# A change to a kernel

A Trainium2 kernel in raw Bass. Each change is traced through the code before it is run; then its result is given, and at the end why.

## The inputs

The reference program's inputs, by name, type and shape:

~~~text
L0_attn_hidden_states: float32 [4, 512, 256]
L0_attn_conv_w: float32 [8192, 1, 4]
L0_attn_w_qkv: float32 [256, 8192]
L0_attn_w_z: float32 [256, 4096]
L0_attn_w_b: float32 [256, 32]
L0_attn_w_a: float32 [256, 32]
L0_attn_w_out: float32 [4096, 256]
L0_attn_dt_bias: float32 [32]
L0_attn_A_log: float32 [32]
L0_attn_norm_w: float32 [128]
L0_ffn_router_weight: float32 [64, 256]
L0_ffn_e_bias: float32 [64]
L0_ffn_w_gate: float32 [64, 256, 88]
L0_ffn_w_up: float32 [64, 256, 88]
L0_ffn_w_down: float32 [64, 88, 256]
L0_ffn_sh_gate: float32 [256, 88]
L0_ffn_sh_up: float32 [256, 88]
L0_ffn_sh_down: float32 [88, 256]
L1_attn_qkv_w: float32 [256, 768]
L1_attn_qkv_b: float32 [768]
L1_attn_out_w: float32 [256, 256]
L1_attn_out_b: float32 [256]
L1_ffn_router_w: float32 [8, 256]
L1_ffn_w1: float32 [8, 256, 128]
L1_ffn_w2: float32 [8, 256, 128]
L1_ffn_w3: float32 [8, 128, 256]
~~~

## The kernel

This version passes the check below. Parts that the changes do not touch are left out, as marked.

~~~python
import numpy as np
import concourse.bass as bass
from concourse import mybir
from contextlib import ExitStack, contextmanager
F32 = mybir.dt.float32
I32 = mybir.dt.int32
U32 = mybir.dt.uint32
BF16 = mybir.dt.bfloat16
F32R = mybir.dt.float32r
ALU = mybir.AluOpType
ACT = mybir.ActivationFunctionType
AX = mybir.AxisListType
P = 128
B, S, D = 4, 512, 256
KT = D // P
NT = B * S // P
NC = S // P
HV, HK = 32, 16
TAPS = 4
NE, NG, TOPG, TOPK, CAP = 64, 8, 4, 8, 128
EPG = NE // NG
FE = 88
ROUTE_SCALE = 2.5
G_FLOOR = -200.0
EARLY = NT
UNITS = EARLY + NE
# ... lines 27 to 29 left out
def heads_loop(nc, name, engine, count, first=0):
# ... lines 31 to 39 left out
class Chain:
    def __init__(self, eng, sem, start=0):
        self.eng, self.sem, self.n = eng, sem, start
# ... lines 43 to 46 left out
    def wait(self):
        self.eng.wait_ge(self.sem, self.n)
# ... lines 49 to 58 left out
def layernorm_and_gates(nc, A, R, adram, xnbuf, xbuf, routes):
    beta, gamma, ngamma, gtot = (R["gates"][:, k, :, :] for k in range(4))
    slot_u, put_u, ident, xnS = R["slot_u"], R["put_u"], R["ident"], R["xnS"]
    x = R["acc"][:, :, :, :].rearrange("p b c d -> p (b c) d")
    with ExitStack() as ctx:
        sb = lambda n, s, d=F32: ctx.enter_context(nc.sbuf_tensor("p1_" + n, s, d))
        sem = lambda n: ctx.enter_context(nc.semaphore("p1_" + n))
# ... lines 66 to 86 left out
        sp = sb("sp", [P, NT, HV])
# ... lines 88 to 93 left out
        gs = sb("gs", [P, NT, NG])
# ... lines 95 to 111 left out
        ps = [ctx.enter_context(nc.psum_tensor(f"p1_ps{i}", [P, 512], F32)) for i in range(6)]
        place2 = ctx.enter_context(nc.psum_tensor("p1_place2", [P, 1024], F32))
        x_loaded = [sem(f"x_loaded{b}") for b in range(B)]
        consts_loaded, consts_made = sem("consts_loaded"), sem("consts_made")
        normed, transposed, evacuated = sem("normed"), sem("transposed"), sem("evacuated")
        projected, bar_ready, scored = sem("projected"), sem("bar_ready"), sem("scored")
        z_ready, exp_ready, halves_ready, inverted = sem("z_ready"), sem("exp_ready"), sem("halves_ready"), sem("inverted")
        a_ready, a_turned, aT_copied, stored = sem("a_ready"), sem("a_turned"), sem("aT_copied"), sem("stored")
        g_ready, cums, gammas = sem("g_ready"), sem("cums"), sem("gammas")
        sel_ready, placed, coded, best_ready = sem("sel_ready"), sem("placed"), sem("coded"), sem("best_ready")
        zero_set, zeroed = sem("zero_set"), sem("zeroed")
        dve_step, pool_step = sem("dve_step"), sem("pool_step")
# ... lines 124 to 127 left out
        def _(sp_):
            for b in range(B):
                sp_.dma_start(x[:, four(b), :], tiles(A["x"])[:, four(b), :]).then_inc(x_loaded[b], 16)
# ... lines 131 to 139 left out
            for b in range(B):
                sp_.wait_ge(normed, b + 1)
                sp_.dma_start(tiles(xnbuf)[:, four(b), :], xn[:, four(b), :]).then_inc(stored, 16)
# ... lines 143 to 149 left out
            sp_.wait_ge(zeroed, 16 * (UNITS - EARLY) // 4)
        @block.tensor
        def _(pe):
# ... lines 153 to 188 left out
            pe.matmul(ps[0][:, :], triu[:, :], gf, start=True, stop=True).then_inc(cums, 1)
            pe.matmul(ps[1][:, :], ones[:, :], gf, start=True, stop=True).then_inc(cums, 1)
# ... lines 191 to 197 left out
        def _(act):
            def evacuate(b):
                for kt in range(KT):
                    q = b * KT + kt
                    act.wait_ge(transposed, q + 1)
                    act.activation(xnT[:, kt, b * S:(b + 1) * S], ps[q % 2][:, :], ACT.Copy).then_inc(evacuated, 1)
            def gates(b):
                act.wait_ge(projected, b + 1)
                part = ps[2 + b][:, :].rearrange("p (i n) -> p i n", i=4)
                act.activation(bar[:, four(b), :], part[:, :, HV:2 * HV], ACT.Copy).then_inc(bar_ready, 1)
# ... lines 208 to 223 left out
            act.activation(gamma, ps[0][:, :].rearrange("p (i h) -> p i h", i=NT), ACT.Exp).then_inc(gammas, 1)
            act.wait_ge(cums, 2)
            act.activation(gtot, ps[1][:, :].rearrange("p (i h) -> p i h", i=NT), ACT.Exp).then_inc(gammas, 1)
            act.wait_ge(a_turned, 1)
            for c in range(NC):
                act.activation(aT[:, c, :, :], ps[2 + c][0:HV, :].rearrange("h (b t) -> h b t", b=B), ACT.Copy).then_inc(aT_copied, 1)
# ... lines 230 to 352 left out
PLACES = tuple(range(16))
KEYS, QUERIES, EX_IN, KEYS_T, VALUES0_T, VALUES1_T, PRODUCTS0, PRODUCTS1, EX_GATE, QUERIES_T, Z0, VALUES1, VALUES0, EX_UP, EX_DOWN, Z1 = PLACES
# ... lines 355 to 364 left out
FRONT = dict(filled=SLOTS, drained=SLOTS - 2, conv=4, hist=1, silu=2, silu_v1=1, kss=1, vsc=1, s_ready=1, scan=2, diag=2, rho=1, atp=4,
# ... lines 366 to 375 left out
def heads_and_experts(nc, A, R, adram, xnbuf, xbuf, ybuf):
    xnS, ident, acc, put_u = R["xnS"], R["ident"], R["acc"], R["put_u"]
    with ExitStack() as ctx:
        sb = lambda n, s, d=F32: ctx.enter_context(nc.sbuf_tensor("p2_" + n, s, d))
        sem = lambda n: ctx.enter_context(nc.semaphore("p2_" + n))
# ... lines 381 to 383 left out
        cw = sb("cw", [P, 4, TAPS])
# ... lines 385 to 424 left out
        wgu = [sb(f"wgu{p}", [P, KT, 2, FE]) for p in range(2)]
        wd = [sb(f"wd{p}", [FE, D]) for p in range(2)]
# ... lines 427 to 431 left out
        psum = lambda n, k: ctx.enter_context(nc.psum_tensor("p2_" + n, [P, 512 * k], F32))
# ... lines 433 to 437 left out
        s = {n: sem(n) for n in PER}
        s |= {(n, p): sem(f"{n}{p}") for n in PER_DMA for p in range(2)}
        scattered = [sem(f"scattered{p}") for p in range(2)]
        tail_in = [sem(f"tail_in{k}") for k in range(TAIL_BUFS)]
        tail = {n: sem("tail_" + n) for n in ("turned", "xT", "gu", "gs", "h", "down", "y")}
        w_in, w_high, w_split, cw_in, wo_in, wo_ready, gk_ready = (sem(n) for n in ("w_in", "w_high", "w_split", "cw_in", "wo_in", "wo_ready", "gk_ready"))
        dstep, const_in, init, init2 = sem("dstep"), sem("const_in"), sem("init"), sem("init2")
        def wait(eng, name, kh, c, n, ago=0):
            eng.wait_ge(s[name], kh * (NC * PER[name]) + (c + AHEAD - ago) * PER[name] + n)
        def wait_place(eng, name, kh, c, f, ago=0):
            wait(eng, name, kh, c + (f in LATE), f + 1, ago)
        def wait_dma(eng, name, kh, c, ago=0):
# ... lines 450 to 463 left out
        def gate(kind, c, b, v):
# ... lines 465 to 471 left out
        def wait_drained(eng, kh, c, f, ago=0):
# ... lines 473 to 485 left out
        with nc.Block() as block:
            @block.sync
            def _(sp):
                sp.dma_start(normw[:, :], A["norm_w"]).then_inc(const_in, 16)
                sp.dma_start(masks[:, :, :], A["masks"]).then_inc(const_in, 16)
                sp.dma_start(identc[:, :], A["identc"]).then_inc(const_in, 16)
# ... lines 492 to 494 left out
                for n in FRONT:
                    sp.sem_inc(s[n], AHEAD * PER[n])
                for n in BACK:
                    sp.sem_inc(s[n], (AHEAD - 1) * PER[n])
                for n in OUTER:
                    sp.sem_inc(s[n], (AHEAD - 2) * PER[n])
                sp.sem_inc(wo_ready, 1)
                sp.sem_inc(gk_ready, 2)
                for n in PER_DMA:
                    for p in range(2):
                        sp.sem_inc(s[n, p], 2 * PER_DMA[n])
            @block.vector
            def _(dve):
# ... lines 508 to 510 left out
                dve.tensor_copy(identr[:, :, :], ident[:, :].unsqueeze(1).to_broadcast([P, B, P])).then_inc(init, 1)
                dve.wait_ge(init, 10)
                dve.wait_ge(w_in, 32)
                dve.tensor_copy(cw[:, :, :], cw_raw[:, :, :]).then_inc(cw_in, 1)
# ... lines 515 to 528 left out
        def _(sp):
            FIRST = EARLY // NC
            def step(kh, c, early):
# ... lines 532 to 534 left out
                             adram[bass.ds(2 * kh, 2), c, :].partition_broadcast(P)).then_inc(s["ab_in", p], 16)
                wait_place(sp, "filled", kh, c, EX_DOWN, ago=2)
                if early:
                    n = kh * NC + c
# ... lines 539 to 546 stand in the diff
                            sp.wait_ge(scattered[k], EARLY // 2 * TOPK * 16)
                    sp.dma_start(xe[p][:, :], xbuf[bass.ds(kh * (NC * CAP) + c * CAP, CAP), :]).then_inc(s["ex_in", p], 16)
                    sp.dma_start(wgu[p][:, :, :, :].rearrange("p k u n -> p (k u n)"), A["w_gu"][bass.ds(kh * NC + c - EARLY, 1), :, :].rearrange("o p n -> (o p) n")).then_inc(s["ex_in", p], 16)
                    sp.dma_start(wd[p][:, :], A["w_down"][bass.ds(kh * NC + c - EARLY, 1), :, :].rearrange("o p n -> (o p) n")).then_inc(s["ex_in", p], 16)
# ... lines 551 to 554 left out
                if c == 1:
                    wait(sp, "outp", kh, 0, 1, ago=1)
                    sp.dma_start(wout[:, :, :], A["w_out"][bass.ds(kh, 1), :, :].rearrange("o p n -> (o p) n").rearrange("p (k n) -> p k n", k=2)).then_inc(wo_in, 16)
# ... lines 558 to 565 left out
            for j in range(TAIL):
                x_, gu_, d_ = tail_buffers(j)
                k, unit = j % TAIL_BUFS, STEPS + j
                if j >= TAIL_BUFS:
                    sp.wait_ge(tail["down"], j - TAIL_BUFS + 1)
                elif j < 2:
                    wait_place(sp, "filled", HK, j - 2, EX_DOWN)
                else:
                    wait(sp, "o", HK, -2, 2)
                sp.dma_start(x_, xbuf[unit * CAP:(unit + 1) * CAP, :]).then_inc(tail_in[k], 16)
                sp.dma_start(gu_.rearrange("p k u n -> p (k u n)"), A["w_gu"][unit - EARLY, :, :]).then_inc(tail_in[k], 16)
# ... lines 577 to 582 stand in the diff
                    wait(pe, "atp", kh, step, 2 * (before - PRODUCTS0) + 2)
                else:
                    wait(pe, "drained", kh, step, ACT_PLACES.index(before) + 1)
            def project(kh, c, ty):
                f = CHANNELS[ty]
                slot_free(kh, c, f)
                if c == 0:
                    pe.wait_ge(w_split, kh * 3 + ty // 2 + 1)
# ... lines 591 to 597 stand in the diff
                if batches[0] % 2 == 0:
                    slot_free(kh, c, f)
                    if c == 0:
                        pe.wait_ge(w_split, kh * 3 + 3)
                for b in batches:
                    for n, (kt, wp, xp) in enumerate(PARTS):
                        m = pe.matmul(psF[f % 2][:, (b % 2) * 2 * P:(b % 2 + 1) * 2 * P], xnS[:, xp, kt, b * S + c * P:b * S + (c + 1) * P], w_hl[:, wp, kt, 4 * P:6 * P],
                                      start=(n == 0), stop=(n == len(PARTS) - 1))
                if batches[-1] % 2:
                    m.then_inc(s["filled"], 1)
            def turn(kh, c, f, src, made, n):
                slot_free(kh, c + (f in LATE), f)
                wait(pe, made, kh, c, n)
                for b in range(B):
                    m = pe.transpose(psF[f % 2][:, b * P:(b + 1) * P], src(b), ident[:, :])
                m.then_inc(s["filled"], 1)
            def products(kh, c, half):
                f = PRODUCTS[half]
                slot_free(kh, c, f)
                wait(pe, "silu", kh, c, 2)
# ... lines 618 to 624 stand in the diff
                if l == 1:
                    wait(pe, "tt", kh, c, 1, ago=2)
                pe.nop(nofuse=True)
                for n in range(2 * B):
# ... lines 629 to 632 left out
            def level_y(kh, c, l):
                wait(pe, "xs", kh, c, l)
# ... lines 635 to 676 left out
            def keys_state(kh, c):
                if c == 0:
                    pe.sem_inc(s["ks"], PER["ks"])
# ... lines 680 to 685 left out
            def queries_state(kh, c, v):
                if c == 0:
                    pe.sem_inc(s["qs"], 1)
                    return
                if v == 0:
                    wait(pe, "acc", kh, c, 1, ago=1)
# ... lines 692 to 705 left out
            def within(kh, c):
                if c == 0:
                    wait(pe, "acc", kh, c, 1, ago=1)
# ... lines 709 to 715 left out
            def state_update(kh, c):
                if c == -1:
                    pe.sem_inc(s["su"], PER["su"])
# ... lines 719 to 724 left out
            def turn_out(kh, c):
                for v in range(2):
                    wait(pe, "on", kh, c, v + 1)
                    for b in range(B):
                        m = pe.transpose(psO[v][:, b * P:(b + 1) * P], O1[:, v, b, :], ident[:, :])
# ... lines 730 to 735 left out
                    for v in range(2):
                        m = pe.matmul(psOO[:, b * D:(b + 1) * D], ont[:, v, b, :], wout[:, v, :], start=(v == 0), stop=(v == 1))
                if batches[-1] == B - 1:
                    m.then_inc(s["outp"], 1)
# ... lines 740 to 745 stand in the diff
                        m = pe.transpose(psF[f % 2][:, kt * P:(kt + 1) * P], xe[p][:, kt * P:(kt + 1) * P], ident[:, :])
                elif f in (EX_GATE, EX_UP):
                    if f == EX_GATE:
                        wait_drained(pe, kh, c, EX_IN)
                    for kt in range(KT):
                        m = pe.matmul(psF[f % 2][0:FE, 0:P], wgu[p][:, kt, (EX_GATE, EX_UP).index(f), :], xeT[:, kt, :], start=(kt == 0), stop=(kt == KT - 1))
                else:
                    wait(pe, "hh", kh, c, 1)
                    m = pe.matmul(psF[f % 2][:, 0:D], hb[:, :], wd[p][:, :], start=True, stop=True)
                m.then_inc(s["filled"], 1)
            def step(kh, c):
# ... lines 757 to 775 left out
                turn(kh, c, QUERIES_T, lambda b: kq[c % 2][:, b, Q_, :], "silu", 2)
# ... lines 777 to 799 left out
            def tail_stage(j):
                if j < TAIL:
                    pe.wait_ge(tail_in[j % TAIL_BUFS], 48 * (j // TAIL_BUFS + 1))
                    if j >= 2:
                        pe.wait_ge(tail["xT"], j - 1)
# ... lines 805 to 811 left out
                if 0 <= j - 1 < TAIL:
                    i = j - 1
                    pe.wait_ge(tail["xT"], i + 1)
# ... lines 815 to 819 left out
                if 0 <= j - 2 < TAIL:
# ... lines 821 to 826 left out
                    pe.matmul(tail_down(i), tail_h[i % 2], tail_buffers(i)[2], start=True, stop=True).then_inc(tail["down"], 1)
            slot_free(HK, 0, KEYS)
            slot_free(HK, 0, QUERIES)
            pe.sem_inc(s["filled"], 4)
# ... lines 831 to 854 left out
        def _(act):
            def evacuate(kh, c, ty):
                f = CHANNELS[ty]
                wait(act, "filled", kh, c, f + 1)
                wait(act, "hist", kh, c, 1, ago=1)
                act.activation(xr[:, ty, :, TAPS - 1:], b4(psF[f % 2][:, :]), ACT.Copy)
                if ty >= 2:
                    wait_place(act, "filled", kh, c, VALUES_T[ty - 2], ago=1)
                act.activation(y[:, ty, :, :], b4(psF[f % 2][:, :]), ACT.Copy, scale=cw[:, ty, TAPS - 1:TAPS]).then_inc(s["drained"], 1)
            def silu(kh, c, ty):
                wait(act, "conv", kh, c, CONV_AT[ty])
                if ty < 2:
                    wait(act, "ks" if ty == K_ else "qs", kh, c, 2, ago=2)
                    wait(act, "filled", kh, c, PRODUCTS1 + 1, ago=2)
# ... lines 869 to 871 left out
                act.activation(dst, y[:, ty, :, :], ACT.Silu).then_inc(s[made], 1)
            def silu_z(kh, c, half):
                f = Z1 if half else Z0
                wait(act, "filled", kh, c, f + 1)
                wait(act, "og", kh, c, 2, ago=2)
                act.activation(zs[c % 2][:, :, 2 * half:2 * half + 2, :], psF[f % 2][:, :].rearrange("p (b v t) -> p v b t", b=2, v=2), ACT.Silu).then_inc(s["drained"], 1)
            def squares(kh, c, u):
                p, f = c % 2, (KEYS_T, QUERIES_T)[u]
                wait(act, "filled", kh, c, f + 1)
# ... lines 881 to 885 left out
            def keys_copy(kh, c):
                wait(act, "su", kh, c, 2, ago=2)
                act.activation(ktok[c % 2][:, :, :], b4(psF[KEYS_T % 2][:, :]), ACT.Copy).then_inc(s["drained"], 1)
            def compact(kh, c):
# ... lines 890 to 892 left out
                for q in range(4):
                    act.activation(heads(ATc[quad(q), :, :, :]), heads(ATP[c % 2][quad(q), :, :, 0, quad(q)]), ACT.Copy).then_inc(s["compact"], 1)
            def values(kh, c, v):
                f = VALUES_T[v]
                wait_place(act, "filled", kh, c, f)
# ... lines 898 to 902 left out
            def inverse_copy(kh, c, l):
# ... lines 904 to 911 left out
                act.activation(dst, src, ACT.Copy).then_inc(s["xs" if l < 5 else "join_xs"], 1)
            def queries(kh, c, v):
                if c == 0:
                    act.sem_inc(s["qg"], 1)
# ... lines 916 to 921 left out
            def w_copy(kh, c):
                for v in range(2):
# ... lines 924 to 926 left out
                    act.activation(Ws[:, v, :, :], b4(psS[v][:, :]), ACT.Copy).then_inc(s["wsb"], 1)
# ... lines 928 to 933 left out
            def out_turned(kh, c, v):
# ... lines 935 to 937 left out
                act.activation(ont[:, v, :, :], b4(psO[v][:, :]), ACT.Copy).then_inc(s["ont"], 1)
            def store_expert(kh, c):
                wait_drained(act, kh, c, EX_DOWN)
                act.dma_start(ybuf[bass.ds(kh * (NC * CAP) + c * CAP, CAP), :], ye[c % 2][:, :]).then_inc(s["y_out", c % 2], 16)
            def expert(kh, c, f):
                wait_place(act, "filled", kh, c, f)
                if f == EX_IN:
                    wait(act, "filled", kh, c, EX_UP + 1, ago=1)
# ... lines 946 to 955 left out
            def halves(kh, c):
                wait(act, "dd", kh, c, 5)
                wait(act, "join_mm", kh, c, 4, ago=1)
                for q in range(2):
                    act.activation(heads(D64[quad(q), :, :, quad(q)]), heads(Dc[0][quad(q), :, :, :]), ACT.Copy).then_inc(s["d64"], 1)
            def level5(kh, c):
# ... lines 962 to 964 left out
                act.activation(heads(T[quad(0), :, :, quad(1)]), part(0), ACT.Copy, scale=-1.0).then_inc(s["t5"], 1)
                act.activation(heads(T[quad(2), :, :, quad(3)]), part(2), ACT.Copy, scale=-1.0).then_inc(s["t5"], 1)
                act.activation(heads(D64[quad(1), :, :, quad(0)]), part(1), ACT.Copy, scale=-1.0).then_inc(s["t5"], 1)
# ... lines 968 to 1018 left out
            wait(act, "filled", HK, 0, KEYS_T + 1)
            wait(act, "hist", HK, 0, 1, ago=1)
            act.sem_inc(s["drained"], 4)
            def tail_stage(j):
                if j < TAIL:
# ... lines 1024 to 1028 left out
                    act.activation(tail_xT[j % 2], tail_ps(j)[:, 0:D].rearrange("p (k t) -> p k t", k=KT), ACT.Copy).then_inc(tail["xT"], 1)
                if 0 <= j - 1 < TAIL:
# ... lines 1031 to 1034 left out
                    act.activation(tail_gs[i % 2], tail_ps(i)[0:FE, D:D + P], ACT.Silu).then_inc(tail["gs"], 1)
                if 0 <= j - 2 < TAIL:
                    i, p = j - 2, j % 2
                    act.wait_ge(tail["down"], i + 1)
                    act.wait_ge(s["y_out", p], (STEPS // 2 + 2 + i // 2) * 16)
                    act.activation(ye[p][:, :], tail_down(i), ACT.Copy).then_inc(tail["y"], 1)
                    act.wait_ge(tail["y"], i + 1)
                    act.dma_start(ybuf[(STEPS + i) * CAP:(STEPS + i + 1) * CAP, :], ye[p][:, :]).then_inc(s["y_out", p], 16)
# ... lines 1043 to 1066 left out
        def _(dve):
# ... lines 1068 to 1107 left out
            def decayed_products(kh, c, half):
                f = PRODUCTS[half]
                wait(dve, "filled", kh, c, f + 1)
# ... lines 1111 to 1139 left out
            def residual(kh, c, v):
                if c == 0:
                    dve.sem_inc(s["r"], 1)
# ... lines 1143 to 1160 left out
            def new_state(kh, c, v):
                if c == -1:
                    dve.sem_inc(s["st"], 1)
# ... lines 1164 to 1172 left out
            def row_scales(kh, c, front=True):
                x, r_, tmp, mxh = (sm[:, k, :, :] for k in range(4))
                p = c % 2
                if front:
                    wait_drained(dve, kh, c, QUERIES_T)
# ... lines 1178 to 1187 left out
            def gather_out(kh, c):
                wait(dve, "outp", kh, c, 1)
                a = acc[:, :, c % NC, :]
                dve.tensor_tensor(a, a, psOO[:, :].rearrange("p (b n) -> p b n", b=B), ALU.add).then_inc(s["acc"], 1)
            def step(kh, c):
# ... lines 1193 to 1210 left out
                if c == NC - 1:
                    dve.wait_ge(w_in, kh * 32 + 64)
                    wait(dve, "filled", kh, c, QUERIES + 1)
# ... lines 1214 to 1228 left out
                if c == NC - 1:
                    dve.tensor_copy(cw[:, :, :], cw_raw[:, :, :]).then_inc(cw_in, 1)
                    high_part(dve, 1)
                level(kh, c, 4)
                if c == NC - 1:
                    wait(dve, "filled", kh, c, Z1 + 1)
# ... lines 1235 to 1242 left out
            def tail_hidden(j):
                dve.wait_ge(tail["gs"], j + 1)
                if j >= 2:
                    dve.wait_ge(tail["down"], j - 1)
                else:
                    wait(dve, "w", HK, -2, 2)
                dve.tensor_tensor(tail_h[j % 2], tail_gs[j % 2], tail_ps(j)[0:FE, D + P:D + 2 * P], ALU.mult).then_inc(tail["h"], 1)
# ... lines 1250 to 1266 left out
        def _(pool):
# ... lines 1268 to 1279 left out
            def rho_w(kh, c):
                if c == -1:
                    pool.sem_inc(s["wr"], PER["wr"])
# ... lines 1283 to 1288 left out
            def state_decay(kh, c):
                if c <= 0:
                    pool.sem_inc(s["decayed"], PER["decayed"])
# ... lines 1292 to 1311 left out
            def scatter(kh, c, choices):
                if choices[0] == 0:
                    wait_dma(pool, "ex_in", kh, c)
# ... lines 1315 to 1317 left out
            def step(kh, c, early=False):
# ... lines 1319 to 1340 left out
                wait(pool, "filled", kh, c, EX_DOWN + 1, ago=1)
# ... lines 1342 to 1355 left out
            for kh in range(EARLY // NC):
                for c in range(NC):
                    step(kh, c, True)
            with heads_loop(nc, "heads_pool", mybir.EngineType.Pool, HK, first=EARLY // NC) as (kh, announce):
# ... lines 1360 to 1363 left out
            for v in range(2):
                gated(HK, -1, v)
            normed(HK, -1)
NH1, DH1, E1, F1 = 32, 8, 8, 128
# ... lines 1368 to 1376 stand in the diff
SLOT_ROWS = ((0, 6, 6, 4, 6, 4, 0, 2), (0, 4, 6, 4, 6, 4, 0, 2), (0, 4, 6, 4, 6, 4, 0, 0), (0,) * E1)
def rows_until(c, e):
    return B * TOPK + sum(sum(SLOT_ROWS[i]) for i in range(c)) + sum(SLOT_ROWS[c][:e]) + BIAS_ROWS * min(c + 1, NC - 1)
def combine_and_layer1(nc, A, R, routes, xnbuf, ybuf, wdram, out):
    ident, acc, slot_u = R["ident"], R["acc"], R["slot_u"]
    with ExitStack() as ctx:
        sb = lambda n, s, d=F32: ctx.enter_context(nc.sbuf_tensor("p3_" + n, s, d))
        sem = lambda n: ctx.enter_context(nc.semaphore("p3_" + n))
        kept = sb("kept", [P, ROUTES])
        code = kept[:, 0:NT * NE].rearrange("p (i e) -> p i e", i=NT)
        weight = kept[:, NT * NE:2 * NT * NE].rearrange("p (i e) -> p i e", i=NT)
        best = kept[:, 2 * NT * NE:].rearrange("p (i k) -> p i k", i=NT)
# ... lines 1389 to 1395 stand in the diff
        outb = sb("outb", [P, D])
        rt = sb("rt", [P, KT, E1])
        w1 = sb("w1", [P, E1, KT, F1])
        w2 = sb("w2", [P, E1, KT, F1])
# ... lines 1400 to 1406 left out
        xnt = [sb(f"xnt{p}", [P, KT, B, P]) for p in range(2)]
        lgs = sb("lgs", [P, B, E1])
# ... lines 1409 to 1411 left out
        gap = sb("gap", [P, B])
# ... lines 1413 to 1416 left out
        cwT = sb("cwT", [E1 * B, P])
        wbc = sb("wbc", [P, E1, B, P])
        qkv = sb("qkv", [P, B, 3 * D])
        rot = sb("rot", [P, B - 1, 2 * D])
        prod = sb("prod", [P, B, D])
# ... lines 1422 to 1426 left out
        gs = [sb(f"gs{p}", [F1, B, P]) for p in range(2)]
        h = [sb(f"h{p}", [F1, B, P]) for p in range(2)]
        psum = lambda n, k: ctx.enter_context(nc.psum_tensor("p3_" + n, [P, 512 * k], F32))
        psM, psD = psum("psM", 2), psum("psD", 2)
# ... lines 1431 to 1440 stand in the diff
        scale = float(DH1) ** -0.5
        def wait(eng, name, c, n, ago=0):
            value = (c - ago) * PER3[name] + n + FIRST3.get(name, 0)
            if value > 0:
                eng.wait_ge(s[name], value)
        def bt(ap):
            return ap.rearrange("p (b t) -> p b t", b=B)
        def bn(ap):
            return ap.rearrange("p (b n) -> p b n", b=B)
# ... lines 1450 to 1455 stand in the diff
                             (iota8[:, :], A["iota"][0:E1].partition_broadcast(P))):
                sp.dma_start(dst, src).then_inc(w_in, 16)
# ... lines 1458 to 1466 stand in the diff
                wait(sp, "wd_st", c, 16)
                for i, (e0, e1) in enumerate(SPREAD):
# ... lines 1469 to 1477 stand in the diff
            wait(sp, "x2", NC - 1, 1)
            sp.dma_start(o_t[NC - 1, :, :, :], acc[:, :, NC - 1, :]).then_inc(s["stored"], 16)
            sp.wait_ge(s["stored"], 16 * NC)
        @block.gpsimd
        def _(pool):
            issued = [0]
            def gathers(until):
                for n in range(issued[0], min(until, ROWS)):
                    c, k, b = n // (TOPK * B), n // B % TOPK, n % B
                    if n >= RING:
                        pool.wait_ge(s["combined"], n - RING + 1)
                    pool.indirect_dma_start(out=ring[n % RING][:, :], out_offset=None, in_=ybuf,
                                            in_offset=bass.IndirectOffsetOnAxis(ap=slot_u[:, b * NC + c, k:k + 1], axis=0)).then_inc(g_in[n % RING // 2], 16)
                issued[0] = max(issued[0], min(until, ROWS))
            def weighted(c, e):
                wait(pool, "gs", c, e + 1)
                pool.wait_ge(wbc_in[[e0 <= e < e1 for e0, e1 in SPREAD].index(True)], 16 * (c + 1))
                pool.tensor_tensor(gs[e % 2][:, :, :], gs[e % 2][:, :, :], wbc[:, e, :, :], ALU.mult).then_inc(s["gw"], 1)
            def out_bias(c):
                wait(pool, "xn1", c, 1)
                a_ = acc[:, :, c, :]
                pool.tensor_tensor(a_, a_, outb[:, :].unsqueeze(1).to_broadcast([P, B, D]), ALU.add).then_inc(s["ob"], 1)
            gathers(B * TOPK + RING)
# ... lines 1501 to 1505 left out
                        out_bias(c)
                    gathers(rows_until(c, e) + RING)
            for r in range(RING // 2):
# ... lines 1509 to 1514 stand in the diff
                        wait(pe, free, c, e - 1)
                    else:
                        wait(pe, free, c, E1 - 1 + e, ago=1)
                    for kt in range(KT):
                        m = pe.matmul(bt(ps[e % 2][:, :]), w[:, e, kt, :], xnt[c % 2][:, kt, :, :], start=(kt == 0), stop=(kt == KT - 1))
                    m.then_inc(s[done], 1)
            def down(c, e):
                wait(pe, "h", c, e + 1)
                if e == 0:
                    wait(pe, "qkv_sb", c, B - 1)
                    wait(pe, "cwT", c, 1)
                for b in range(B):
                    m = pe.matmul(psD[:, b * D:(b + 1) * D], h[e % 2][:, b, :], w3[:, e, :], start=(e == 0 and b % 2 == 0), stop=(e == E1 - 1 and b % 2 == 1))
                m.then_inc(s["down"], 1)
# ... lines 1529 to 1534 stand in the diff
                    m.then_inc(s["xT_ps"], 1)
            def logits(c):
                wait(pe, "xT", c, 2)
                for b in range(B):
                    for kt in range(KT):
                        m = pe.matmul(psM[:, b * E1:(b + 1) * E1], xnt[c % 2][:, kt, b, :], rt[:, kt, :], start=(kt == 0), stop=(kt == KT - 1))
                m.then_inc(s["lg"], 1)
            def attention_in(c):
                for b in range(B):
                    if b == 0:
                        wait(pe, "moe", c, 1, ago=1)
                    elif b == 1:
                        wait(pe, "lgs", c, 1)
                        wait(pe, "x2", c, 1, ago=1)
                    else:
                        wait(pe, "qkv_sb", c, b - 1)
                    for n0, n1 in ((0, 512), (512, 3 * D)):
                        for kt in range(KT):
                            m = pe.matmul((psM if b % 2 else psD)[:, n0:n1], xnt[c % 2][:, kt, b, :], qkvw[:, kt, n0:n1], start=(kt == 0), stop=(kt == KT - 1))
                    m.then_inc(s["qkv"], 1)
            def turn_weights(c):
                wait(pe, "cw", c, 1)
                wait(pe, "qkv_sb", c, B - 1)
                pe.transpose(weights_ps, cwt[:, :, :].rearrange("p e b -> p (e b)"), ident[:, :]).then_inc(s["cwT_ps"], 1)
            def attention_out(c):
                wait(pe, "ctx", c, 1)
                if c + 1 < NC:
                    wait(pe, "lgs", c + 1, 1)
                else:
                    wait(pe, "qkv_sb", c, B)
                for kt in range(KT):
                    for b in range(B):
                        m = pe.transpose(psM[:, 512 * kt + b * P:512 * kt + (b + 1) * P], ctxv[:, b, kt * P:(kt + 1) * P], ident[:, :])
                    m.then_inc(s["cT_ps"], 1)
                wait(pe, "cT", c, 2)
                for b in range(B):
# ... lines 1571 to 1576 stand in the diff
            attention_in(0)
            turn_weights(0)
            pe.wait_ge(w_late, 48)
            for c in range(NC):
                for e in range(E1):
                    gate_up(c, e)
                    if e:
                        down(c, e - 1)
                if c + 1 < NC:
                    turn(c + 1)
                down(c, E1 - 1)
# ... lines 1588 to 1591 left out
                    attention_in(c + 1)
                    turn_weights(c + 1)
        @block.scalar
        def _(act):
# ... lines 1596 to 1601 stand in the diff
                wait(act, "lg", c, 1)
                wait(act, "gap", c, 1, ago=1)
                act.activation(lgs[:, :, :], psM[:, 0:B * E1].rearrange("p (b e) -> p b e", b=B), ACT.Copy).then_inc(s["lgs"], 1)
            def two_weights(c):
                wait(act, "gap", c, 1)
                act.activation(eg[:, :], gap[:, :], ACT.Exp, scale=-1.0).then_inc(s["egap"], 1)
            def weights_out(c):
# ... lines 1609 to 1614 stand in the diff
            weights_out(0)
            for c in range(NC):
                for e in range(E1):
                    wait(act, "gate", c, e + 1)
# ... lines 1619 to 1622 left out
                    act.activation(gs[e % 2][:, :, :], bt(psG[e % 2][:, :]), ACT.Silu).then_inc(s["gs"], 1)
# ... lines 1624 to 1629 left out
                for kt in range(KT):
                    wait(act, "cT_ps", c, kt + 1)
                    act.activation(cT[:, kt, :, :], bt(psM[:, 512 * kt:512 * (kt + 1)]), ACT.Copy).then_inc(s["cT"], 1)
# ... lines 1633 to 1636 left out
        def _(dve):
            count = [0]
            taken = [0]
# ... lines 1640 to 1649 left out
            for a_ in range(B - 1):
                link(dve.memset(sc[:, a_, a_ + 1:, :], MASKED / scale))
            def weights(n):
                c, k, b = n // (TOPK * B), n // B % TOPK, n % B
# ... lines 1654 to 1657 left out
            def rows(number):
                for n in range(taken[0], taken[0] + number):
                    c, k, b = n // (TOPK * B), n // B % TOPK, n % B
                    if n % 2 == 0:
                        dve.wait_ge(g_in[n % RING // 2], 32 * (n // RING + 1))
                    if k:
                        dve.wait_ge(s["combined"], n - B + 1)
                    a_ = acc[:, b, c, :]
                    dve.scalar_tensor_tensor(a_, ring[n % RING][:, :], rw[:, b * NC + c, k:k + 1], a_, ALU.mult, ALU.add).then_inc(s["combined"], 1)
                    if c == 0:
# ... lines 1668 to 1680 stand in the diff
                mark(dve.tensor_tensor(total, stats[:, :, 1], stats[:, :, 4], ALU.add))
                mark(dve.tensor_tensor(dif, stats[:, :, 1], stats[:, :, 4], ALU.subtract))
                link(dve.tensor_tensor(var, stats[:, :, 2], stats[:, :, 5], ALU.add))
                mark(dve.tensor_scalar(mean, total, 0.5, None, ALU.mult))
# ... lines 1685 to 1688 left out
                wait(dve, "xT_ps", c, 2, ago=1)
                for b in range(B):
                    m = dve.tensor_scalar(xc[:, b, :], a_[:, b, :], mean[:, b:b + 1], rstd[:, b:b + 1], ALU.subtract, ALU.mult)
                m.then_inc(s["xn1"], 1)
            def two_best(c):
                wait(dve, "lgs", c, 1)
                for b in range(B):
                    link(dve.max(top[:, b, :], lgs[:, b, :]))
                    link(dve.max_index(topi[:, b, :], top[:, b, :], lgs[:, b, :]))
                link(dve.tensor_copy(topf[:, :, :], topi[:, :, :]))
                dve.tensor_tensor(gap[:, :].unsqueeze(2), top[:, :, 0:1], top[:, :, 1:2], ALU.subtract).then_inc(s["gap"], 1)
# ... lines 1700 to 1702 left out
            def spread_weights(c):
                wait(dve, "egap", c, 1)
# ... lines 1705 to 1709 left out
                wait(dve, "cwT_ps", c, 1, ago=1)
                dve.tensor_tensor(cwt[:, :, :].rearrange("p e b -> p b e"), oh[:, 0, :, :], oh[:, 1, :, :], ALU.add).then_inc(s["cw"], 1)
            def with_bias(c):
                for b in range(B):
                    wait(dve, "qkv", c, b + 1)
                    dve.tensor_tensor(qkv[:, b, :], (psM if b % 2 else psD)[:, 0:3 * D], qkvb[:, :], ALU.add).then_inc(s["qkv_sb"], 1)
                    if b < B - 1 and c + 1 < NC:
                        rows(BIAS_ROWS // 3)
            def rotary(c):
                wait(dve, "qkv_sb", c, B)
                n = 2 * NH1
                x = qkv[:, 1:B, 0:2 * D].rearrange("p b (h d) -> p b h d", d=DH1)
# ... lines 1722 to 1728 left out
            def score(c, a_):
                n = a_ + 1
                link(dve.tensor_tensor(prod[:, 0:n, :], qkv[:, a_, 0:D].unsqueeze(1).to_broadcast([P, n, D]), qkv[:, 0:n, D:2 * D], ALU.mult))
                link(dve.tensor_reduce(sc[:, a_, 0:n, :], prod[:, 0:n, :].rearrange("p t (h d) -> p t h d", d=DH1), AX.X, ALU.add))
# ... lines 1733 to 1740 left out
            def values(c, a_):
                n = a_ + 1
                if a_ == 0:
                    wait(dve, "cT_ps", c, 2, ago=1)
                link(dve.tensor_tensor(prod[:, 0:n, :].rearrange("p t (h d) -> p t h d", d=DH1), ex[:, a_, 0:n, :].unsqueeze(3).to_broadcast([P, n, NH1, DH1]),
                                       qkv[:, 0:n, 2 * D:].rearrange("p t (h d) -> p t h d", d=DH1), ALU.mult))
                m = dve.tensor_reduce(ctxv[:, a_, :], prod[:, 0:n, :].rearrange("p t n -> p n t"), AX.X, ALU.add)
                if a_ < B - 1:
# ... lines 1749 to 1751 left out
            def hidden(c, e):
                wait(dve, "gw", c, e + 1)
                wait(dve, "up", c, e + 1)
                if e >= 2:
                    wait(dve, "down", c, e - 1)
                else:
                    wait(dve, "down", c, E1 - 1 + e, ago=1)
                dve.tensor_tensor(h[e % 2][:, :, :], gs[e % 2][:, :, :], bt(psU[e % 2][:, :]), ALU.mult).then_inc(s["h"], 1)
            def experts_out(c):
                wait(dve, "down", c, E1)
                wait(dve, "ob", c, 1)
                a_ = acc[:, :, c, :]
                dve.tensor_tensor(a_, a_, bn(psD[:, :]), ALU.add).then_inc(s["moe"], 1)
# ... lines 1765 to 1772 left out
                    values(c, 1)
                elif e > 5:
                    values(c, e - 4)
            dve.wait_ge(kept_in, 16)
# ... lines 1777 to 1783 stand in the diff
            spread_weights(0)
            dve.wait_ge(w_in, 16 * 8)
            with_bias(0)
            for c in range(NC):
                for e in range(E1):
# ... lines 1789 to 1793 left out
                    if e == 4:
                        rows(SLOT_ROWS[c][e])
                        softmax(c)
                    else:
                        attention_part(c, e)
                        rows(SLOT_ROWS[c][e])
# ... lines 1800 to 1802 left out
                wait(dve, "moe", c, 1)
                wait(dve, "out_ps", c, 1)
                a_ = acc[:, :, c, :]
                dve.tensor_tensor(a_, a_, bn(psM[:, :]), ALU.add).then_inc(s["x2"], 1)
# ... lines 1807 to 1809 left out
def build_program(nc, A, out):
    adram = nc.dram_tensor("decays", (HV, NC, B, P), F32, kind="Internal").ap()
    xnbuf = nc.dram_tensor("tokens_in", (B * S, D), F32, kind="Internal").ap()
    xbuf = nc.dram_tensor("expert_in", (UNITS * CAP, D), F32, kind="Internal").ap()
    ybuf = nc.dram_tensor("expert_out", (UNITS * CAP, D), F32, kind="Internal").ap()
    wdram = nc.dram_tensor("expert_weights", (NC, E1 * B, P), F32, kind="Internal").ap()
    routes = nc.dram_tensor("routes", (P, ROUTES), F32, kind="Internal").ap()
    with ExitStack() as ctx:
        sb = lambda n, s, d=F32: ctx.enter_context(nc.sbuf_tensor(n, s, d))
        R = dict(xnS=sb("xnS", [P, 2, KT, B * S], F32R), gates=sb("gates", [P, 4, NT, HV]), slot_u=sb("slot_u", [P, NT, TOPK], U32), put_u=sb("put_u", [P, NT, TOPK], U32),
                 ident=sb("ident", [P, P]), acc=sb("acc", [P, B, NC, D]))
        layernorm_and_gates(nc, A, R, adram, xnbuf, xbuf, routes)
        heads_and_experts(nc, A, R, adram.rearrange("h c b t -> h c (b t)"), xnbuf, xbuf, ybuf)
        combine_and_layer1(nc, A, R, routes, xnbuf, ybuf, wdram, out)
# ... lines 1824 to 1829 left out
    return dict(ident=np.eye(P, dtype=f), triu=(p[:, None] <= p).astype(f), triu_x=(p[:, None] < p).astype(f), ones=np.ones((P, P), f),
                lt8=(g < g[:, None]).astype(f).reshape(-1), iota=np.arange(NE, dtype=f), slot2=(2 * CAP * (EARLY + np.arange(NE))).astype(f), masks=np.tile(np.stack(joins, 1).astype(f), (P // BLK, 1, 1)),
                identc=np.tile(np.eye(BLK, dtype=f), (P // BLK, 1)), cos=np.cos(angle).astype(f), sin=(np.sin(angle) * sign).astype(f))
def layouts(i):
# ... lines 1834 to 1836 left out
    wq, cw = i["L0_attn_w_qkv"], i["L0_attn_conv_w"][:, 0, :]
# ... lines 1838 to 1841 left out
    return dict(
# ... lines 1843 to 1849 left out
        sh_gu=np.stack([i["L0_ffn_sh_gate"], i["L0_ffn_sh_up"]], 1).reshape(KT, P, 2 * FE).transpose(1, 0, 2).reshape(P, KT * 2 * FE),
# ... lines 1851 to 1853 left out
def kernel(**inputs):
# ... lines 1855 to 1858 left out
    A = {n: nc.dram_tensor("in_" + n, a.shape, mybir.dt.from_np(a.dtype), kind="ExternalInput").ap() for n, a in arrays.items()}
# ... lines 1860 to 1863 left out
~~~

## The check

Each version is built for the chip and then run in the instruction-level simulator with its race detector on. The run must end, and the outputs must be finite and agree with the reference within bounds. A version can fail by a data race, a semaphore race, a deadlock, NaN or inf, wrong values, a read of memory that it has not written, or a refusal by the build. The simulator fills memory that was never written with NaN and refuses most reads of bytes that still belong to an earlier tile.

## Change 1, to the kernel above

~~~diff
--- before.py
+++ after.py
@@ -539,8 +539,7 @@
                     if n >= 2:
                         sp.wait_ge(scattered[p], n // 2 * TOPK * 16)
                     sp.dma_start(xe[p][:, :], xnbuf[n * P:(n + 1) * P, :]).then_inc(s["ex_in", p], 16)
-                    sp.dma_start(wgu[p][:, :, :, :].rearrange("p k u n -> p (k u n)"), A["sh_gu"]).then_inc(s["ex_in", p], 16)
-                    sp.dma_start(wd[p][:, :], A["sh_down"]).then_inc(s["ex_in", p], 16)
+                    sp.sem_inc(s["ex_in", p], 32)
                 else:
                     if kh is FIRST and c == 0:
                         for k in range(2):
@@ -577,6 +576,10 @@
                 sp.dma_start(d_, A["w_down"][unit - EARLY, :, :]).then_inc(tail_in[k], 16)
         @block.tensor
         def _(pe):
+            def has_unit(kh, c):
+                return kh * NC + c >= EARLY
+            def filled(kh, c, f):
+                return 1 if has_unit(kh, c) else 1 + {QUERIES: 1, PRODUCTS1: 1, VALUES0: 2}.get(f, 0)
             def slot_free(kh, c, f):
                 before, step = PLACES[(f - 2) % SLOTS], c - (f < 2)
                 if before in PRODUCTS:
@@ -591,7 +594,7 @@
                 for n, (kt, wp, xp) in enumerate(PARTS):
                     m = pe.matmul(b4(psF[f % 2][:, :]), w_hl[:, wp, kt, ty * P:(ty + 1) * P], xnS[:, xp, kt, :].rearrange("p (b t) -> p b t", b=B)[:, :, c * P:(c + 1) * P],
                                   start=(n == 0), stop=(n == len(PARTS) - 1))
-                m.then_inc(s["filled"], 1)
+                m.then_inc(s["filled"], filled(kh, c, f))
             def project_z(kh, c, batches):
                 half = batches[0] // 2
                 f = Z1 if half else Z0
@@ -618,7 +621,7 @@
                 k = kq[c % 2]
                 for b in (2 * half, 2 * half + 1):
                     m = pe.matmul(psF[f % 2][:, (b % 2) * 2 * P:(b % 2 + 1) * 2 * P].rearrange("p (u t) -> p u t", u=2), k[:, b, K_, :], k[:, b, :, :], start=True, stop=True)
-                m.then_inc(s["filled"], 1)
+                m.then_inc(s["filled"], filled(kh, c, f))
             def level_x(kh, c, l):
                 wait(pe, "dd", kh, c, l)
                 wait(pe, "masked", kh, c, 1 if l < 3 else 2)
@@ -740,6 +743,8 @@
             def expert(kh, c, f):
                 p = c % 2
                 slot_free(kh, c + (f in LATE), f)
+                if not has_unit(kh, c):
+                    return
                 if f == EX_IN:
                     wait_dma(pe, "ex_in", kh, c)
                     for kt in range(KT):
@@ -1368,9 +1373,9 @@
 MASKED = -66504.0
 RING = 16
 ROWS = NC * TOPK * B
-PER3 = dict(combined=B * TOPK, x1=1, xn1=1, xT_ps=2, xT=2, lg=1, lgs=1, gap=1, egap=1, cw=1, cwT_ps=1, cwT=1, wd_st=16, qkv=B, qkv_sb=B,
+PER3 = dict(combined=B * TOPK, xn1=1, xT_ps=2, xT=2, lg=1, lgs=1, gap=1, egap=1, cw=1, cwT_ps=1, cwT=1, wd_st=16, qkv=B, qkv_sb=B,
             sc=1, ex=1, ctx=1, cT_ps=2, cT=2, out_ps=1, x2=1, gate=E1, gs=E1, gw=E1, up=E1, h=E1, down=E1, ob=1, moe=1, stored=16)
-SHARED = 0
+SHARED = NC
 FIRST3 = dict(xT_ps=2 * SHARED, xT=2 * SHARED, gate=SHARED, gs=SHARED, up=SHARED, h=SHARED, down=SHARED, moe=SHARED)
 SPREAD = ((0, 1), (1, 2), (2, 4), (4, 8))
 BIAS_ROWS = 6
@@ -1389,7 +1394,8 @@
         junk = sb("junk", [P, 8, NE])
         rw = sb("rw", [P, NT, TOPK])
         ring = [sb(f"ring{r}", [P, D]) for r in range(RING)]
-        ysh = [sb(f"ysh{p}", [P, B, D]) for p in range(2)]
+        sh_gu = sb("sh_gu", [P, KT, 2, FE])
+        sh_down = sb("sh_down", [FE, D])
         qkvw = sb("qkvw", [P, KT, 3 * D])
         qkvb = sb("qkvb", [P, 3 * D])
         outw = sb("outw", [P, KT, D])
@@ -1431,10 +1437,12 @@
         psG = [psum(f"psG{i}", 1) for i in range(2)]
         psU = [psum(f"psU{i}", 1) for i in range(2)]
         weights_ps = psD[0:E1 * B, 3 * D:3 * D + P]
+        qkv_flat = qkv[:, :, :].rearrange("p b n -> p (b n)")
+        xs = [qkv_flat[:, g * B * D:(g + 1) * B * D].rearrange("p (b d) -> p b d", b=B) for g in range(3)] + [prod[:, :, :]]
         s = {n: sem(n) for n in PER3}
         g_in = [sem(f"g_in{r}") for r in range(RING // 2)]
         wbc_in = [sem(f"wbc_in{i}") for i in range(len(SPREAD))]
-        ysh_in = [sem(f"ysh_in{p}") for p in range(2)]
+        xs_in = [sem(f"xs_in{i}") for i in range(2)]
         kept_in, w_in, w_late = sem("kept_in"), sem("w_in"), sem("w_late")
         dstep = sem("dstep")
         block = ctx.enter_context(nc.Block())
@@ -1450,6 +1458,11 @@
         @block.sync
         def _(sp):
             sp.dma_start(kept[:, :], routes).then_inc(kept_in, 16)
+            x_t = xnbuf.rearrange("(s c p) d -> c p s d", s=B, c=NC)
+            sp.dma_start(sh_gu[:, :, :, :].rearrange("p k u n -> p (k u n)"), A["sh_gu"]).then_inc(xs_in[0], 16)
+            sp.dma_start(sh_down[:, :], A["sh_down"]).then_inc(xs_in[0], 16)
+            for g in range(NC):
+                sp.dma_start(xs[g], x_t[g, :, :, :]).then_inc(xs_in[g // 2], 16)
             for dst, src in ((qkvw[:, :, :], A["qkv_w"]), (outw[:, :, :], A["out_w"]), (rt[:, :, :], A["router1"]),
                              (qkvb[:, :], A["qkv_b"].partition_broadcast(P)), (outb[:, :], A["out_b"].partition_broadcast(P)),
                              (cos[:, :, :], A["cos"].partition_broadcast(P)), (sin[:, :, :], A["sin"].partition_broadcast(P)),
@@ -1458,9 +1471,6 @@
             for dst, src in ((w1[:, :, :, :], A["w1"]), (w2[:, :, :, :], A["w2"]), (w3[:, :, :], A["w3"])):
                 sp.dma_start(dst, src).then_inc(w_late, 16)
             o_t = out.rearrange("(s c p) d -> c p s d", s=B, c=NC)
-            y_t = ybuf[0:EARLY * P, :].rearrange("(s c p) d -> c p s d", s=B, c=NC)
-            for c in range(2):
-                sp.dma_start(ysh[c][:, :, :], y_t[c, :, :, :]).then_inc(ysh_in[c], 16)
             for c in range(NC):
                 wait(sp, "cwT", c, 1)
                 sp.dma_start(wdram[c, :, :], cwT[:, :]).then_inc(s["wd_st"], 16)
@@ -1469,9 +1479,6 @@
                     wait(sp, "gw", c, e1, ago=1)
                     sp.dma_start(wbc[:, e0:e1, :, :].rearrange("p e b t -> p (e b t)"),
                                  wdram[c, e0 * B:e1 * B, :].rearrange("e t -> (e t)").partition_broadcast(P)).then_inc(wbc_in[i], 16)
-                if c + 2 < NC:
-                    wait(sp, "x1", c, 1)
-                    sp.dma_start(ysh[c % 2][:, :, :], y_t[c + 2, :, :, :]).then_inc(ysh_in[c % 2], 16)
                 if c:
                     wait(sp, "x2", c, 1, ago=1)
                     sp.dma_start(o_t[c - 1, :, :, :], acc[:, :, c - 1, :]).then_inc(s["stored"], 16)
@@ -1509,6 +1516,29 @@
                 pool.wait_ge(g_in[r], 32 * ROWS // RING)
         @block.tensor
         def _(pe):
+            def shared_turn(g):
+                pe.wait_ge(xs_in[g // 2], 64 if g < 2 else 32)
+                if g:
+                    pe.wait_ge(s["xT"], 2 * g)
+                for kt in range(KT):
+                    for b in range(B):
+                        m = pe.transpose(psM[:, 512 * kt + b * P:512 * kt + (b + 1) * P], xs[g][:, b, kt * P:(kt + 1) * P], ident[:, :])
+                    m.then_inc(s["xT_ps"], 1)
+            def shared_gate_up(g):
+                pe.wait_ge(s["xT"], 2 * g + 2)
+                for u, (ps, done, free) in enumerate(((psG, "gate", "gs"), (psU, "up", "h"))):
+                    if g >= 2:
+                        pe.wait_ge(s[free], g - 1)
+                    for kt in range(KT):
+                        m = pe.matmul(bt(ps[g % 2][0:FE, :]), sh_gu[:, kt, u, :], xnt[g % 2][:, kt, :, :], start=(kt == 0), stop=(kt == KT - 1))
+                    m.then_inc(s[done], 1)
+            def shared_down(g):
+                pe.wait_ge(s["h"], g + 1)
+                if g:
+                    pe.wait_ge(s["moe"], g)
+                for b in range(B):
+                    m = pe.matmul(psD[:, b * D:(b + 1) * D], h[g % 2][0:FE, b, :], sh_down[:, :], start=True, stop=True)
+                m.then_inc(s["down"], 1)
             def gate_up(c, e):
                 for w, ps, done, free in ((w1, psG, "gate", "gs"), (w2, psU, "up", "h")):
                     if e >= 2:
@@ -1529,6 +1559,8 @@
             def turn(c):
                 wait(pe, "xn1", c, 1)
                 wait(pe, "qkv_sb", c, B, ago=1)
+                if c == 0:
+                    wait(pe, "xT", c, 0)
                 for kt in range(KT):
                     for b in range(B):
                         m = pe.transpose(psM[:, 512 * kt + b * P:512 * kt + (b + 1) * P], xc[:, b, kt * P:(kt + 1) * P], ident[:, :])
@@ -1571,6 +1603,12 @@
                     for kt in range(KT):
                         m = pe.matmul(psM[:, b * D:(b + 1) * D], cT[:, kt, b, :], outw[:, kt, :], start=(kt == 0), stop=(kt == KT - 1))
                 m.then_inc(s["out_ps"], 1)
+            for g in range(NC):
+                shared_turn(g)
+                shared_gate_up(g)
+                if g:
+                    shared_down(g - 1)
+            shared_down(NC - 1)
             pe.wait_ge(w_in, 16 * 8)
             turn(0)
             logits(0)
@@ -1596,6 +1634,8 @@
             def turned(c):
                 for kt in range(KT):
                     wait(act, "xT_ps", c, kt + 1)
+                    if c < 2:
+                        act.wait_ge(s["up"], c + 3)
                     wait(act, "up", c, E1, ago=2)
                     act.activation(xnt[c % 2][:, kt, :, :], bt(psM[:, 512 * kt:512 * (kt + 1)]), ACT.Copy).then_inc(s["xT"], 1)
             def logits_out(c):
@@ -1609,6 +1649,16 @@
                 wait(act, "cwT_ps", c, 1)
                 wait(act, "wd_st", c, 16, ago=1)
                 act.activation(cwT[:, :], weights_ps, ACT.Copy).then_inc(s["cwT"], 1)
+            for g in range(NC):
+                for kt in range(KT):
+                    act.wait_ge(s["xT_ps"], 2 * g + kt + 1)
+                    if g >= 2:
+                        act.wait_ge(s["up"], g - 1)
+                    act.activation(xnt[g % 2][:, kt, :, :], bt(psM[:, 512 * kt:512 * (kt + 1)]), ACT.Copy).then_inc(s["xT"], 1)
+                act.wait_ge(s["gate"], g + 1)
+                if g >= 2:
+                    act.wait_ge(s["h"], g - 1)
+                act.activation(gs[g % 2][0:FE, :, :], bt(psG[g % 2][0:FE, :]), ACT.Silu).then_inc(s["gs"], 1)
             turned(0)
             logits_out(0)
             two_weights(0)
@@ -1668,13 +1718,25 @@
                         for later in range(3):
                             weights(3 * n + TOPK * B + later)
                 taken[0] += number
+            def shared_hidden(g):
+                dve.wait_ge(s["gs"], g + 1)
+                dve.wait_ge(s["up"], g + 1)
+                if g >= 2:
+                    dve.wait_ge(s["down"], g - 1)
+                dve.tensor_tensor(h[g % 2][0:FE, :, :], gs[g % 2][0:FE, :, :], bt(psU[g % 2][0:FE, :]), ALU.mult).then_inc(s["h"], 1)
+            def shared_add(g):
+                dve.wait_ge(s["down"], g + 1)
+                if g == 0:
+                    dve.wait_ge(s["combined"], taken[0])
+                a_ = acc[:, :, g, :]
+                dve.tensor_tensor(a_, a_, bn(psD[:, :]), ALU.add).then_inc(s["moe"], 1)
+                if g == 0:
+                    dve.wait_ge(s["moe"], 1)
             def layernorm(c):
                 mean, dif, var, rstd, tmp, mxh, total = (st[:, k, :] for k in range(7))
                 wait(dve, "combined", c, B * TOPK)
                 a_ = acc[:, :, c, :]
-                dve.wait_ge(ysh_in[c % 2], 16 * (c // 2 + 1))
-                dve.tensor_tensor(a_, a_, ysh[c % 2][:, :, :], ALU.add).then_inc(s["x1"], 1)
-                wait(dve, "x1", c, 1)
+                dve.wait_ge(s["moe"], SHARED)
                 for b in range(B):
                     mark(dve.bn_stats(stats[:, b, :], a_[:, b, :]))
                 settled()
@@ -1777,7 +1839,14 @@
             for n in range(TOPK * B):
                 weights(n)
             settled()
-            rows(B * TOPK)
+            rows(6)
+            shared_hidden(0)
+            for g in range(NC):
+                rows(5)
+                if g + 1 < NC:
+                    shared_hidden(g + 1)
+                shared_add(g)
+            rows(6)
             settled()
             layernorm(0)
             two_best(0)
~~~

### Trace

1. Hunks in order.
- SP early branch: the `wgu`/`wd` loads become `sem_inc(s["ex_in", p], 32)`.
- PE: new `has_unit`, `filled`; `project` and `products` add 1, 2 or 3 to `s["filled"]`.
- PE `expert`: returns after `slot_free` for units below `EARLY` = 16.
- `PER3` loses `x1`; `SHARED` = 4, which shifts `FIRST3`.
- `ysh` gives way to `sh_gu`, `sh_down`; `xs` aliases `qkv` and `prod`; `xs_in` replaces `ysh_in`.
- Phase 3 SP: six new loads; the `ysh` loads and the `x1` wait go.
- Phase 3 PE: `shared_turn` (`psM`), `shared_gate_up` (`psG`, `psU`), `shared_down` (`psD`); `turn(0)` waits on `xT`.
- Phase 3 ACT: a wait on `up` in `turned`; new copies into `xnt`, Silu into `gs`.
- Phase 3 DVE: `shared_hidden`, `shared_add`; `layernorm` waits on `moe`; `rows(32)` is split.

2. `ex_in`. Each unit still adds 16 + 32 = 48. Can Pool's `wait_dma(pool, "ex_in", kh, c)` pass before `xe[p]` lands? Unit n's total needs the full 16 of its DMA. Unit n+2 adds nothing until `sp.wait_ge(scattered[p], n // 2 * TOPK * 16)` passes, which follows the scatter that follows Pool's wait. That line closes it.

3. `has_unit` compares `kh * NC + c` with 16 inside Python conditions. The PE loop that supplies `kh` is left out; the trace takes the printed meaning, false for kh = 0 to 3.

4. Count of `filled` in an early step. Four places are skipped: EX_IN (2), EX_GATE (8), EX_UP (13), EX_DOWN (14). The extras are QUERIES +1, PRODUCTS1 +1, VALUES0 +2, so the step total stays 16. Relative to the step base: KEYS 1, QUERIES 3, KEYS_T 4, the two value turns 5 and 6, PRODUCTS0 7, PRODUCTS1 9, QUERIES_T 10, Z0 11, VALUES1 12, VALUES0 15, Z1 16. Every wait `f + 1` is reached, and no real place is announced before its own matmul.

5. PE writes into `psF`. `slot_free` stands before the `return`, so PE still waits on `atp` for PRODUCTS0 at the EX_GATE place, and on `drained` at the other three. The later write of Z0 into `psF[0]` therefore remains behind DVE's read of PRODUCTS0. PE against the readers stays ordered.

6. ACT's `expert` is unchanged and still begins with `wait_place(act, "filled", kh, c, f)`. For EX_GATE in step (0, 0) the threshold is base + 9, and PE's target for that place is `psF[8 % 2]`, i.e. `psF[0]`. What does that bank hold? PRODUCTS0, place 6. DVE's `decayed_products` is released by `wait(dve, "filled", kh, c, f + 1)` at base + 7, and `slot_free` names `atp` ≥ 2 as the end of that use. Before the change, base + 9 came from the gate matmul, issued after PE's wait on `atp`, so ACT stood behind DVE. Now base + 9 comes from the PRODUCTS1 matmul, whose `slot_free` concerns VALUES1_T only; the `atp` wait comes afterwards and no `filled` increment hangs on it until QUERIES_T. ACT's drain of the EX_GATE place and DVE's read of PRODUCTS0 thus meet on `psF[0]` with no printed semaphore between them, in each of the 16 early steps. The Trainium skill, "PSUM — Partial Sum Buffer", states that any two different engines on one bank and quadrant collide, a ScalarE read with a VectorE read included. ACT's step order and the body of its `expert` are left out. On the printed lines this is an unordered bank conflict.

7. Waits that leave with the skipped block: `wait_dma(pe, "ex_in")`, `wait_drained(pe, kh, c, EX_IN)` and `wait(pe, "hh", kh, c, 1)`. The first two guarded PE reads that no longer happen. The third also tied the maker of `hb` to the EX_DOWN increment, and through it to ACT's next step. EX_DOWN's count now rides on VALUES0, so ACT's gate output of step n+1 is no longer held behind the `hh` instruction of step n by this chain. The lines that write those buffers are left out; a second possible race.

8. Stale data. EX_IN finds KEYS in `psF[0]`, EX_GATE finds PRODUCTS0, EX_UP finds VALUES1 in `psF[1]`, EX_DOWN finds VALUES0: all written over 512 columns, so no unwritten read. `store_expert` puts junk in `ybuf` rows 0 to 2047; their printed reader `y_t` is removed, and `slot2` starts at `EARLY`.

9. Phase 3 loads. `qkv` has 4 × 768 = 3072 columns = 3 × 1024; `prod` is [128, 4, 256]. `xs_in[0]` gets `sh_gu`, `sh_down`, `xs[0]`, `xs[1]`: 64, as waited; `xs_in[1]` gets 32. `qkv` is next written in `with_bias` after `qkv` ≥ 1, raised by a matmul later than the transposes; the Trainium skill, "TensorE: Matmul & The Clock Gate", gives matmuls start and end in program order. `prod` is written later still on DVE. SBUF shrinks, since 8 KiB of `ysh` go and about 2.4 KiB come.

10. Shared loop by hand. g = 0: turn raises `xT_ps` to 2, ACT raises `xT` to 2, `gate` = `up` = 1, `gs` = 1, `h` = 1. g = 1: turn waits `xT` ≥ 2 before reusing `psM`; `shared_down(0)` needs `h` ≥ 1. g = 2: ACT rewrites `xnt[0]` after `up` ≥ 1; PE rewrites `psG[0]`, `psU[0]` after `gs` ≥ 1, `h` ≥ 1; `shared_hidden(2)` waits `down` ≥ 1 for `h[0]`. `shared_down(1)` needs `h` ≥ 2 and `moe` ≥ 1, both issued on DVE before `shared_hidden(2)`. g = 3 ends at `xT` 8, the others 4, matching `FIRST3`. No cycle. The four `psD` matmuls are single groups, so `start=True` twice in a bank loses nothing.

11. Hand-over to the main loop. `gate_up(0, e)` waits −8 + 7 + e + 4 = 3 + e on `gs` and `h`, the counts of g = 2 and 3. `hidden(0, e)` waits 3 + e on `down`. `turn(0)` waits `xT` ≥ 8; `turned(0)`, `turned(1)` wait `up` ≥ 3, 4; `turned(2)` waits 12. `attention_in(0)` waits `moe` ≥ 4 before writing `psD`. Each buffer is covered.

12. `acc`. Rows: 6 + 4 × 5 + 6 = 32. `shared_add(0)` waits `combined` ≥ 11 and is followed by `moe` ≥ 1, fencing chunk 0 on both sides. Chunks 1 to 3 are next touched after `dve.wait_ge(s["moe"], SHARED)`. The sum equals the old `ysh` addition, over partitions 0 to 87 that were all written.

13. Weighing. Phase 3 closes throughout. The first fault met should be step 6, in step (0, 0) of phase 2: ACT and DVE on `psF[0]` without order. Step 7 ranks second, as a possible SBUF race. A pass would need unprinted ACT waits to cover both, and step 3 leaves a build refusal open. The forecast is a data race.

Verdict before the run: it fails with a data race (chance of passing: 24 in 100).

### Result

The version failed with a data race.

~~~text
PsumBankConflict: PSUM bank conflict (core 0): Activation READ(p2_psF0) and the earlier DVE READ(p2_psF0) both use PSUM bank 0, partitions 0-31, and nothing orders them: the earlier instruction is DVE instruction #171 and engine Activation is only synchronized with DVE instructions through #164.
Prior Instruction I-35031 : DVE TensorTensor wait:S[p2_diag]>=R[DVE_tmp_35028] out=[dt.float32@p2_ATP0_set+1024:[[2048, 128], [1, 512]]] in=[dt.float32@p2_psF0_set:[[512, 128], [1, 512]], dt.float32@p2_E_set+512:[[1024, 128], [128, 2], [0, 2], [1, 128]]] op=AluOpType.mult  update:S[p2_atp]++1
Current Instruction I-33950 : ACT Activation wait:S[p2_hh]>=R[Activation_tmp_33846] out=[dt.float32@p2_gsb_set:[[128, 88], [1, 128]]] in=[dt.float32@p2_psF0_set:[[512, 88], [1, 128]], 0, 1, 0] func=ActivationFunctionType.Silu  update:S[p2_drained]++1
~~~

## Trying a fix

Step 6 found this fault: `p2_psF0` is the bank, `I-33950` (Silu into `p2_gsb`) ACT's EX_GATE drain, `I-35031` (update `p2_atp`) DVE's product read. ACT, ordered only through #164, needs #171. EX_GATE's count must follow its `slot_free`, and each skipped place's count all earlier counts; EX_DOWN's must also follow `hh`.

~~~diff
--- before.py
+++ after.py
@@ -579,6 +579,4 @@
             def has_unit(kh, c):
                 return kh * NC + c >= EARLY
-            def filled(kh, c, f):
-                return 1 if has_unit(kh, c) else 1 + {QUERIES: 1, PRODUCTS1: 1, VALUES0: 2}.get(f, 0)
             def slot_free(kh, c, f):
                 before, step = PLACES[(f - 2) % SLOTS], c - (f < 2)
@@ -595,5 +593,5 @@
                     m = pe.matmul(b4(psF[f % 2][:, :]), w_hl[:, wp, kt, ty * P:(ty + 1) * P], xnS[:, xp, kt, :].rearrange("p (b t) -> p b t", b=B)[:, :, c * P:(c + 1) * P],
                                   start=(n == 0), stop=(n == len(PARTS) - 1))
-                m.then_inc(s["filled"], filled(kh, c, f))
+                m.then_inc(s["filled"], 1)
             def project_z(kh, c, batches):
                 half = batches[0] // 2
@@ -622,5 +620,5 @@
                 for b in (2 * half, 2 * half + 1):
                     m = pe.matmul(psF[f % 2][:, (b % 2) * 2 * P:(b % 2 + 1) * 2 * P].rearrange("p (u t) -> p u t", u=2), k[:, b, K_, :], k[:, b, :, :], start=True, stop=True)
-                m.then_inc(s["filled"], filled(kh, c, f))
+                m.then_inc(s["filled"], 1)
             def level_x(kh, c, l):
                 wait(pe, "dd", kh, c, l)
@@ -745,4 +743,8 @@
                 slot_free(kh, c + (f in LATE), f)
                 if not has_unit(kh, c):
+                    if f == EX_DOWN:
+                        wait(pe, "hh", kh, c, 1)
+                    wait(pe, "filled", kh, c + (f in LATE), f)
+                    pe.sem_inc(s["filled"], 1)
                     return
                 if f == EX_IN:
~~~

ACT's count base + 9 now follows PE's wait for `atp`, hence DVE's read. The wait for f earlier counts keeps the bare increment from overtaking a matmul's. The step total remains 16, and the `hh` wait stood there before, so no new cycle is expected. The bare increment does not vouch for every unrelated matmul before it, on which left-out ACT lines may rely, and phase 3 has not yet been reached. A pass is somewhat likelier than not. Chance of passing: 62 in 100.

The patched version passed the check.

The pass confirms the order supplied at the skipped places and lets phase 3 through in the simulator; the patched version was not run on a chip. It is a cure. The cause's "EX_DOWN's must also follow `hh`" is not shown, and it may be more order than needed. The patch gives up folding the counts into matmuls and adds PE waits; expert work stays skipped. The forecast's worry about ACT rested on left-out lines.

## Why change 1 failed

The rule stands in the message and in the Trainium skill, "PSUM — Partial Sum Buffer": two engines on one bank and quadrant collide, reads included, so a drain whose result is junk needs order too. By that page an overlap on a chip ends with status 1004 and can corrupt DVE's real products (not run). Before the change the EX_GATE count came from the gate matmul, which `slot_free` held behind `atp` ≥ 2.

The trace in hindsight. Step 10 gives one count wrongly, and it decides nothing: besides `xT`, `xT_ps` also ends the shared loop at 8, as `FIRST3` says. Step 6 decided the case, though it rested on left-out lines of ACT's `expert` and step order. The message does not name the step; `ATP0` fits an even `c`, so (0, 0) is likely only. Step 7's second race also rested on left-out lines: the message shows that ACT's Silu carries its own wait on `hh`, and no run reported that race. Step 3's doubt is settled, since the build went through. Steps 9 to 12 concern code that the patched version keeps unchanged, and it passed.

To carry over. When a skipped producer's semaphore count is folded into another instruction while its consumer still runs, list the waits that stood before the skipped increment and check that the new carrier stands behind each of them that the remaining consumer, or anything ordered through it, still needs. A consumer that only reads junk from PSUM still needs order against the other engine reading that bank in the same quadrant.
